# Attention scores: the negated row maximum enters as an extra contraction row of the Q/K operand, moved there by DMA, in place of a one-hot matmul

A Trainium2 kernel in raw Bass, reviewed for correctness before it was run.

## The reference

~~~python
import numpy as np
import jax
import jax.numpy as jnp
def _softmax(x, axis=-1):
    return jax.nn.softmax(x, axis=axis)
def _gelu(x):
    return jax.nn.gelu(x, approximate=True)
def _silu(x):
    return jax.nn.silu(x)
def _sigmoid(x):
    return jax.nn.sigmoid(x)
def _layernorm(x, axis=-1, eps=1e-05):
    m = jnp.mean(x, axis=axis, keepdims=True)
    v = jnp.var(x, axis=axis, keepdims=True)
    return (x - m) / jnp.sqrt(v + eps)
def _scatter_add(tgt, idx, src, axis=0):
    return tgt.at[idx].add(src)
def _segment_sum(src, seg, n):
    return jax.ops.segment_sum(src, seg, n)
kernel_name = 'mk_macaron_d1_jaxref_r8_90a7e0'
def setup_inputs(seed: int=0):
    np.random.seed(seed)
    _w = jnp.asarray
    def _L0_attn_setup():
        import jax, jax.numpy as jnp
        import numpy as np
        N_HEAD = 16
        EPS = 1e-05
        ROPE_BASE = 10000.0
        key = jax.random.key(seed)
        ks = jax.random.split(key, 6)
        B, T, C = (2, 256, 128)
        s = 0.02
        return {'x': jax.random.normal(ks[0], (B, T, C), dtype=jnp.float32), 'wq': jax.random.normal(ks[1], (C, C), dtype=jnp.float32) * s, 'wk': jax.random.normal(ks[2], (C, C), dtype=jnp.float32) * s, 'wv': jax.random.normal(ks[3], (C, C), dtype=jnp.float32) * s, 'wproj': jax.random.normal(ks[4], (C, C), dtype=jnp.float32) * s, 'g_rms': jnp.ones((C // N_HEAD,), dtype=jnp.float32)}
    _L0_attn_in = _L0_attn_setup()
    def _L0_ffn_setup():
        import jax, jax.numpy as jnp
        import numpy as np
        D_MODEL, D_FF, N_EXP = (128, 512, 8)
        key = jax.random.key(seed)
        ks = jax.random.split(key, 8)
        s = lambda fan_in: 1.0 / np.sqrt(fan_in)
        x = jax.random.normal(ks[0], (4, 256, D_MODEL), dtype=jnp.float32)
        Wr = jax.random.uniform(ks[1], (N_EXP, D_MODEL), jnp.float32, -s(D_MODEL), s(D_MODEL))
        br = jax.random.uniform(ks[2], (N_EXP,), jnp.float32, -s(D_MODEL), s(D_MODEL))
        W1 = jax.random.uniform(ks[3], (N_EXP, D_FF, D_MODEL), jnp.float32, -s(D_MODEL), s(D_MODEL))
        b1 = jax.random.uniform(ks[4], (N_EXP, D_FF), jnp.float32, -s(D_MODEL), s(D_MODEL))
        W2 = jax.random.uniform(ks[5], (N_EXP, D_MODEL, D_FF), jnp.float32, -s(D_FF), s(D_FF))
        b2 = jax.random.uniform(ks[6], (N_EXP, D_MODEL), jnp.float32, -s(D_FF), s(D_FF))
        return {'x': x, 'Wr': Wr, 'br': br, 'W1': W1, 'b1': b1, 'W2': W2, 'b2': b2}
    _L0_ffn_in = _L0_ffn_setup()
    _d = {'L0_attn_x': _L0_attn_in['x'], 'L0_attn_wq': _L0_attn_in['wq'], 'L0_attn_wk': _L0_attn_in['wk'], 'L0_attn_wv': _L0_attn_in['wv'], 'L0_attn_wproj': _L0_attn_in['wproj'], 'L0_attn_g_rms': _L0_attn_in['g_rms'], 'L0_ffn_Wr': _L0_ffn_in['Wr'], 'L0_ffn_br': _L0_ffn_in['br'], 'L0_ffn_W1': _L0_ffn_in['W1'], 'L0_ffn_b1': _L0_ffn_in['b1'], 'L0_ffn_W2': _L0_ffn_in['W2'], 'L0_ffn_b2': _L0_ffn_in['b2']}
    _x0 = _d['L0_attn_x']
    _d['L0_attn_x'] = jax.random.normal(jax.random.fold_in(jax.random.key(seed), 1), (16, 256, 128), dtype=_x0.dtype)
    del _x0
    return _d
def reference(L0_attn_x, L0_attn_wq, L0_attn_wk, L0_attn_wv, L0_attn_wproj, L0_attn_g_rms, L0_ffn_Wr, L0_ffn_br, L0_ffn_W1, L0_ffn_b1, L0_ffn_W2, L0_ffn_b2):
    def _L0_attn_ref(x, wq, wk, wv, wproj, g_rms):
        import jax, jax.numpy as jnp
        import numpy as np
        N_HEAD = 16
        EPS = 1e-05
        ROPE_BASE = 10000.0
        B, T, C = x.shape
        H = N_HEAD
        hd = C // H
        q = (x @ wq.T).reshape(B, T, H, hd)
        k = (x @ wk.T).reshape(B, T, H, hd)
        v = (x @ wv.T).reshape(B, T, H, hd)
        def rms(t):
            var = jnp.mean(t * t, axis=-1, keepdims=True) + EPS
            return g_rms * (t * jax.lax.rsqrt(var))
        q, k = (rms(q), rms(k))
        inv_freq = 1.0 / ROPE_BASE ** (jnp.arange(0, hd, 2, dtype=jnp.float32) / hd)
        freqs = jnp.outer(jnp.arange(T, dtype=jnp.float32), inv_freq)
        cos = jnp.cos(freqs).astype(jnp.bfloat16).astype(jnp.float32)[None, :, None, :]
        sin = jnp.sin(freqs).astype(jnp.bfloat16).astype(jnp.float32)[None, :, None, :]
        def rope(u):
            d = hd // 2
            u1, u2 = (u[..., :d], u[..., d:])
            return jnp.concatenate([u1 * cos + u2 * sin, -u1 * sin + u2 * cos], axis=-1)
        q, k = (rope(q), rope(k))
        qh = q.transpose(0, 2, 1, 3)
        kh = k.transpose(0, 2, 1, 3)
        vh = v.transpose(0, 2, 1, 3)
        scale = 1.0 / jnp.sqrt(jnp.float32(hd))
        scores = jnp.einsum('bhtd,bhsd->bhts', qh, kh) * scale + 1.0
        attn = jax.nn.softmax(scores, axis=-1)
        y = jnp.einsum('bhts,bhsd->bhtd', attn, vh)
        y = y.transpose(0, 2, 1, 3).reshape(B, T, C)
        return y @ wproj.T
    def _L0_ffn_ref(x, Wr, br, W1, b1, W2, b2):
        import jax, jax.numpy as jnp
        import numpy as np
        D_MODEL, D_FF, N_EXP = (128, 512, 8)
        B, S, D = x.shape
        xf = x.reshape(-1, D)
        logits = xf @ Wr.T + br
        expert_idx = jnp.argmax(logits, axis=-1)
        h = jax.nn.relu(jnp.einsum('td,efd->etf', xf, W1) + b1[:, None, :])
        y = jnp.einsum('etf,edf->etd', h, W2) + b2[:, None, :]
        out = y[expert_idx, jnp.arange(xf.shape[0])]
        return out.reshape(B, S, D)
    x = L0_attn_x
    x = x + 0.5 * _L0_ffn_ref(_layernorm(x, axis=-1), L0_ffn_Wr, L0_ffn_br, L0_ffn_W1, L0_ffn_b1, L0_ffn_W2, L0_ffn_b2)
    x = x + _L0_attn_ref(_layernorm(x, axis=-1), L0_attn_wq, L0_attn_wk, L0_attn_wv, L0_attn_wproj, L0_attn_g_rms)
    x = x + 0.5 * _L0_ffn_ref(_layernorm(x, axis=-1), L0_ffn_Wr, L0_ffn_br, L0_ffn_W1, L0_ffn_b1, L0_ffn_W2, L0_ffn_b2)
    return x
_drawn_inputs = setup_inputs
def setup_inputs(seed=0):
    import zlib
    import numpy as np
    out = dict(_drawn_inputs(seed))
    spreads = {'L0_attn_g_rms': (1.0, 0.6)}
    factors = {'L0_attn_wq': 6.196, 'L0_attn_wk': 8.0, 'L0_attn_wv': 5.443, 'L0_attn_wproj': 5.307}
    for name, (base, spread) in spreads.items():
        noise = np.random.default_rng([zlib.crc32(name.encode()), seed]).standard_normal(out[name].shape)
        drawn = base * np.exp(spread * noise) if base else spread * noise
        out[name] = jnp.asarray(drawn.astype(out[name].dtype))
    for name, factor in factors.items():
        out[name] = (out[name] * factor).astype(out[name].dtype)
    return out
~~~

## The kernel before

This version passed the check below.

Parts that the change does not touch are left out, as marked.

~~~python
import concourse.bass as bass
from concourse import mybir
from contextlib import ExitStack
import numpy as np
P = 128
SEQ_TILES = 2
N_SEQ = 16
N_TILES = N_SEQ * SEQ_TILES
T = SEQ_TILES * P
N_HEAD = 16
HD = P // N_HEAD
N_EXP = 8
D_FF = 512
FC = D_FF // P
EPS = 1e-5
S_TILES = N_TILES + N_EXP - 1
CH = 4
N_CHUNK = N_TILES // CH
GH = 4
N_GRP = N_HEAD // GH
R_XS = 8
R_WS = 3
R_YS = 3
LEAD = 5
SPLIT = 3 * HD
R_QK = 8
R_V = 5
MAX_LEAD = 6
QKT_LEAD = 7
FIRST = -18
def program(nc, x, wqkvT, wpT, g_rms, wrT, br, w1T, b1, w2T, b2,
            ident, before, ones, expert_rank, tile_start, rope_cos, rope_sin, out):
    F32, F32R, I32, BF16 = mybir.dt.float32, mybir.dt.float32r, mybir.dt.int32, mybir.dt.bfloat16
    ALU, ACT, AX = mybir.AluOpType, mybir.ActivationFunctionType, mybir.AxisListType.X
    ds = bass.ds
    rows = nc.dram_tensor("rows", [N_TILES * P, 2 * P], F32).ap()
    mid = nc.dram_tensor("mid", [N_TILES * P, P], F32).ap()
# ... lines 38 to 41 left out
    with ctx:
        def sb(name, shape, dt=F32):
            return ctx.enter_context(nc.sbuf_tensor(name, shape, dt))
        def pb(name, shape=(P, 512), dt=F32):
            return ctx.enter_context(nc.psum_tensor(name, list(shape), dt))
        def sem(name):
            return ctx.enter_context(nc.semaphore(name))
        XX = sb("XX", [P, N_TILES, 2 * P])
        X, XN = XX[:, :, 0:P], XX[:, :, P:2 * P]
# ... lines 51 to 58 left out
        I = sb("I", [P, P])
# ... lines 60 to 101 left out
        TokF = sb("TokF", [P, S_TILES])
        TokI = sb("TokI", [P, S_TILES], I32)
        Xs = sb("Xs", [P, R_XS, 2 * P])
        XsT = sb("XsT", [P, 2, P])
        Ws = sb("Ws", [P, R_WS, D_FF])
        Bs = sb("Bs", [P, 2, FC])
        HsT = sb("HsT", [P, 2, FC, P])
        Ys = sb("Ys", [P, R_YS, P])
        QkRaw = sb("QkRaw", [P, 2, 2, SEQ_TILES, P])
        Vg = sb("Vg", [P, R_V, SEQ_TILES, N_HEAD, 32])
        Sq = sb("Sq", [P, 2, 2, SEQ_TILES, P])
        Ss = sb("Ss", [P, 2, SEQ_TILES * 2 * N_HEAD])
        Rr = sb("Rr", [P, 2, SEQ_TILES * 2 * N_HEAD])
        Rot = sb("Rot", [P, 2, 2, SEQ_TILES, P])
        RotB = sb("RotB", [P, 2, SEQ_TILES, P])
        Rn = sb("Rn", [P, 2, SEQ_TILES * 2 * N_HEAD, HD])
        Zero = sb("Zero", [P, HD])
        HL = sb("HL", [P, 2, 2, SEQ_TILES, N_HEAD, 4, HD], F32R)
        QkT = sb("QkT", [P, R_QK, 2, T], F32R)
        Smax = sb("Smax", [P, 2, SEQ_TILES, P])
        NmaxT = sb("NmaxT", [P, 2, T], F32R)
        OneG = sb("OneG", [P, N_GRP])
        OneHot = sb("OneHot", [P, N_GRP, P], F32R)
        Pt = sb("Pt", [P, 2, GH, SEQ_TILES, T])
        YuT = sb("YuT", [P, 2 * N_GRP, T])
        Rden = sb("Rden", [P, SEQ_TILES, N_HEAD])
        Yn = sb("Yn", [P, SEQ_TILES, P])
        YnT = sb("YnT", [P, T])
        PS = pb("PS", [P, 8, 512])
        x_in = [sem(f"x_in{c}") for c in range(N_CHUNK)]
        route_in = sem("route_in")
        w_in = sem("w_in")
        step_done = sem("step_done")
        stats_done = sem("stats_done")
        tables_ready = sem("tables_ready")
        ln_var = sem("ln_var")
        ln_std = sem("ln_std")
        xn_ready = sem("xn_ready")
        xnT_ps = sem("xnT_ps")
        xnT_ready = sem("xnT_ready")
        logits_ps = sem("logits_ps")
        totals_ready = sem("totals_ready")
        counts_ps = sem("counts_ps")
        slots_ready = sem("slots_ready")
# ... lines 146 to 160 left out
        h_ps = sem("h_ps")
        hA_ready = sem("hA_ready")
        hB_ready = sem("hB_ready")
        y_ps = sem("y_ps")
        y_ready = sem("y_ready")
        y_out = [sem(f"y_out{u}") for u in range(R_YS)]
        mid_in = [sem(f"mid_in{c}") for c in range(N_CHUNK)]
        xn_seq = sem("xn_seq")
        filled6 = sem("filled6")
        emptied6 = sem("emptied6")
        filled7 = sem("filled7")
        emptied7 = sem("emptied7")
        ss_sum = sem("ss_sum")
        ss_ready = sem("ss_ready")
        ln_ready = sem("ln_ready")
        rr_ready = sem("rr_ready")
        rot_terms = sem("rot_terms")
        rot_ready = sem("rot_ready")
        rn_ready = sem("rn_ready")
        hi_ready = sem("hi_ready")
        hl_ready = sem("hl_ready")
        smax_ps = sem("smax_ps")
        smax_ready = sem("smax_ready")
        score_ps = sem("score_ps")
        exp_ready = sem("exp_ready")
        rden_ready = sem("rden_ready")
        const_done = sem("const_done")
        block = ctx.enter_context(nc.Block())
        N_ALL = N_SEQ * N_GRP
        END = N_ALL + 9
        def group(m):
            return 0 <= m < N_ALL
        def seq(n, lead):
            b, r = divmod(n + lead, N_GRP)
            return b if r == 0 and 0 <= b < N_SEQ else -1
        use6, use7 = {}, {}
        for n in range(FIRST, END):
            if group(n - 1):
                use6["yu", n - 1] = len(use6) + 1
            for what, lead in (("yb", -5), ("nmaxT", 2), ("ynT", -7), ("proj", -8)):
                if seq(n, lead) >= 0:
                    use7[what, seq(n, lead)] = len(use7) + 1
            for what, lead in (("qkv0", 16), ("qkv1", 14), ("xnT", 17)):
                if seq(n, lead) >= 0:
                    use6[what, seq(n, lead)] = len(use6) + 1
            if group(n + QKT_LEAD):
                use7["qkT", n + QKT_LEAD] = len(use7) + 1
        def count(n, u):
            return len(range(u, n + 1, R_YS))
        @block.sync
        def _(sp):
            for c in range(N_CHUNK):
                a, b = c * CH, (c + 1) * CH
                sp.dma_start(X[:, a:b, :], x_tiles[:, a:b, :]).then_inc(x_in[c], 16)
            for dst, src in ((I, ident), (Wr, wrT), (Br, br.partition_broadcast(P)),
                             (Before, before), (Ones, ones), (Rank, expert_rank),
                             (Start, tile_start)):
                sp.dma_start(dst[:], src).then_inc(route_in, 16)
            sp.dma_start(B1rows[:], b1.rearrange("(r p) -> r p", p=P)).then_inc(w_in, 16)
            for dst, src in ((W2, w2T), (B2, b2.partition_broadcast(P)), (Wqkv, wqkvT), (Wp, wpT),
                             (G8, g_rms.partition_broadcast(P)), (Cos, rope_cos), (Sin, rope_sin)):
                sp.dma_start(dst[:], src).then_inc(w_in, 16)
            def experts(k):
                K0 = k * S_TILES
                for c in range(N_CHUNK):
                    a, b = c * CH, (c + 1) * CH
                    sp.wait_ge(xn_ready, N_CHUNK * k + c + 1)
                    sp.dma_start(row_tiles[:, a:b, :], XX[:, a:b, :]).then_inc(rows_out[c], 16)
                sp.wait_ge(slots_ready, k + 1)
                for t in range(S_TILES):
                    e = sp.value_load(ExpI[0:1, t:t + 1], min_val=0, max_val=N_EXP - 1)
                    if K0 + t >= R_WS:
                        sp.wait_ge(h_ps, K0 + t - R_WS + 1)
                    u = (K0 + t) % R_WS
                    sp.dma_start(Ws[:, u, :], w1T[:, ds(e * D_FF, D_FF)]).then_inc(ws_in[u], 16)
            experts(0)
            for u in range(R_YS):
                sp.wait_ge(y_out[u], 16 * count(S_TILES - 1, u))
            for c in range(N_CHUNK):
                sp.dma_start(X[:, CH * c:CH * c + CH, :], mid_tiles[:, CH * c:CH * c + CH, :]).then_inc(mid_in[c], 16)
            experts(1)
            for u in range(R_YS):
                sp.wait_ge(y_out[u], 16 * count(2 * S_TILES - 1, u))
        @block.gpsimd
        def _(pool):
            nc.gpsimd.iota(Col[:], [[1, P]], channel_multiplier=0, allow_small_or_imprecise_dtypes=True).then_inc(const_done, 1)
            nc.gpsimd.iota(TileCol[:], [[1, S_TILES]], channel_multiplier=0, allow_small_or_imprecise_dtypes=True).then_inc(const_done, 1)
            nc.gpsimd.iota(FromEnd[:], [[-1, N_TILES]], base=N_TILES, channel_multiplier=0, allow_small_or_imprecise_dtypes=True).then_inc(const_done, 1)
            nc.gpsimd.iota(Row[:], [[0, 1]], channel_multiplier=1, allow_small_or_imprecise_dtypes=True).then_inc(const_done, 1)
            nc.gpsimd.memset(Xs[:], 0.0).then_inc(const_done, 1)
            nc.gpsimd.memset(Smax[:], 0.0).then_inc(const_done, 1)
            nc.gpsimd.memset(HL[:, :, :, :, :, 3, :].rearrange("p u q t h d -> p (u q t h) d").bitcast(F32), 0.0).then_inc(const_done, 1)
            nc.gpsimd.memset(Vg[:], 0.0).then_inc(const_done, 1)
            pool.wait_ge(const_done, 8)
            nc.gpsimd.memset(Vg[:, :, :, :, HD:HD + 1], 1.0).then_inc(const_done, 1)
            nc.gpsimd.memset(Zero[:], 0.0).then_inc(const_done, 1)
            pool.wait_ge(const_done, 10)
            def experts(k):
                K0 = k * S_TILES
                dst = [mid, out][k]
                def gather(t):
                    n = K0 + t
                    u = n % R_XS
                    if n >= R_XS:
                        pool.wait_ge(xsT_ps, n - R_XS + 1)
                        pool.wait_ge(y_ready, n - R_XS + 1)
                    pool.indirect_dma_start(
                        Xs[:, u, :], None, rows,
                        bass.IndirectOffsetOnAxis(ap=TokI[:, t:t + 1], axis=0),
                        bounds_check=N_TILES * P - 1, oob_is_err=False).then_inc(xs_in[u], 16)
                def scatter(t):
                    n = K0 + t
                    u = n % R_YS
                    pool.wait_ge(y_ready, n + 1)
                    pool.indirect_dma_start(
                        dst, bass.IndirectOffsetOnAxis(ap=TokI[:, t:t + 1], axis=0),
                        Ys[:, u, :], None,
                        bounds_check=N_TILES * P - 1, oob_is_err=False).then_inc(y_out[u], 16)
                pool.wait_ge(tok_ready, k + 1)
                for c in range(N_CHUNK):
                    pool.wait_ge(rows_out[c], 16 * (k + 1))
                for t in range(S_TILES + LEAD):
                    if t < S_TILES:
# ... lines 284 to 286 left out
            def ids(k):
                wide = [P, N_TILES, S_TILES]
                pool.wait_ge(at_tile, k + 1)
                if k:
                    pool.wait_ge(tok_ps, k)
                nc.gpsimd.tensor_tensor(Ids[:, :, 0, :], AtTile[:],
                                        FromEnd[:].unsqueeze(2).to_broadcast(wide), ALU.mult).then_inc(ids_ready, 1)
                nc.gpsimd.tensor_scalar(Ids[:, :, 1, :], AtTile[:], Row[:, 0:1], None, ALU.mult).then_inc(ids_ready, 1)
            ids(0)
            experts(0)
            pool.wait_ge(tables_ready, 1)
            def rope(b, tt):
                u = b % 2
                pool.wait_ge(emptied6, use6[f"qkv{tt}", b])
                if b >= 2:
                    pool.wait_ge(rn_ready, b - 1)
                if b >= 1:
                    pool.wait_ge(rot_ready, SEQ_TILES * (b - 1) + tt + 1)
                heads = QkRaw[:, u, :, tt, :].rearrange("p q (h d) -> p q h d", d=HD)
                nc.gpsimd.tensor_tensor(Rot[:, u, :, tt, :].rearrange("p q (h d) -> p q h d", d=HD), heads,
                                        RopeA[:, tt].unsqueeze(2).to_broadcast([P, 2, N_HEAD, HD]), ALU.mult)
                half = HD // 2
                swapped = RotB[:, :, tt, :].rearrange("p q (h d) -> p q h d", d=HD)
# ... lines 310 to 313 left out
                last.then_inc(rot_terms, 1)
                pool.wait_ge(rot_terms, 2 * b + tt + 1)
                nc.gpsimd.tensor_tensor(Rot[:, u, :, tt, :], Rot[:, u, :, tt, :], RotB[:, :, tt, :], ALU.add).then_inc(rot_ready, 1)
            def split(b):
                u = b % 2
                pool.wait_ge(rn_ready, b + 1)
                if b >= 2:
                    pool.wait_ge(filled7, use7["qkT", N_GRP * (b - 2) + N_GRP - 1])
                n = SEQ_TILES * N_HEAD
                for qk, slots in ((0, slice(0, 3, 2)), (1, slice(0, 2))):
# ... lines 324 to 327 left out
                last.then_inc(hi_ready, 1)
                pool.wait_ge(hi_ready, b + 1)
                for qk, lo in ((0, 1), (1, 2)):
                    hl = HL[:, u, qk].rearrange("p t h s d -> p (t h) s d")
# ... lines 332 to 344 left out
        def _(pe):
# ... lines 346 to 354 left out
            def route(k):
# ... lines 356 to 369 left out
                nc.tensor.matmul(PS[:, 3, 0:N_EXP], Before[:], tot, start=True, stop=True)
                nc.tensor.matmul(PS[:, 3, N_EXP:2 * N_EXP], Ones[:], tot, start=True, stop=True).then_inc(counts_ps, 1)
            def invert(k):
                pe.wait_ge(ids_ready, 2 * k + 2)
# ... lines 374 to 379 left out
            def experts(k):
                K0 = k * S_TILES
                def x_transpose(t):
                    n = K0 + t
                    pe.wait_ge(xs_in[n % R_XS], 16 * (n // R_XS + 1))
                    if n >= 2:
                        pe.wait_ge(xsT_ready, n - 1)
                    nc.tensor.transpose(PS[:, n % 2, 0:P], Xs[:, n % R_XS, P:2 * P], I[:]).then_inc(xsT_ps, 1)
                def up(t):
                    n = K0 + t
# ... lines 390 to 419 left out
            pe.wait_ge(w_in, 16 * 8)
            nc.tensor.transpose(PS[:, 4, 0:N_EXP * FC], B1rows[:], I[0:N_EXP * FC, 0:N_EXP * FC]).then_inc(b1_ps, 1)
            route(0)
            invert(0)
            experts(0)
            def xn_transpose(b):
                pe.wait_ge(xn_seq, b + 1)
                pe.wait_ge(emptied6, use6["xnT", b] - 1)
                for tt in range(SEQ_TILES):
                    last = nc.tensor.transpose(PS[:, 6, tt * P:(tt + 1) * P], XN[:, SEQ_TILES * b + tt, :], I[:])
                last.then_inc(filled6, 1)
            def project_qkv(b, tt):
                pe.wait_ge(emptied6, use6[f"qkv{tt}", b] - 1)
                nc.tensor.matmul(PS[:, 6, 0:3 * P], XnT[:, b % 2, tt * P:(tt + 1) * P], Wqkv[:],
                                 start=True, stop=True).then_inc(filled6, 1)
            def qk_transpose(m):
                b, g = divmod(m, N_GRP)
                u = b % 2
                heads = slice(GH * g, GH * (g + 1))
                if g == 0:
                    pe.wait_ge(hl_ready, b + 1)
                before7 = [k for k, v in use7.items() if v == use7["qkT", m] - 1]
                if before7 and before7[0][0] != "qkT":
                    pe.wait_ge(emptied7, use7["qkT", m] - 1)
                for qk in range(2):
                    for tt in range(SEQ_TILES):
                        v = HL[:, u, qk, tt, heads].bitcast(F32).rearrange("p h s d -> p (h s d)")
                        last = nc.tensor.transpose(PS[:, 7, qk * T + tt * P:qk * T + (tt + 1) * P], v, I[:])
                last.then_inc(filled7, 1)
            def max_scores(m, pair):
                if pair == 0:
                    pe.wait_ge(emptied7, use7["qkT", m])
                if m or pair:
                    pe.wait_ge(smax_ready, 2 * m + pair)
                for tt in range(SEQ_TILES):
                    for h in (2 * pair, 2 * pair + 1):
                        rows = slice(32 * h, 32 * h + SPLIT)
                        last = nc.tensor.matmul(PS[:, h % 2, tt * T:(tt + 1) * T],
                                                QkT[rows, m % R_QK, 0, tt * P:(tt + 1) * P],
                                                QkT[rows, m % R_QK, 1, :], start=True, stop=True)
                last.then_inc(smax_ps, 1)
            def max_transpose(b):
                pe.wait_ge(smax_ready, 2 * N_GRP * (b + 1))
                for tt in range(SEQ_TILES):
                    last = nc.tensor.transpose(PS[:, 7, tt * P:(tt + 1) * P], Smax[:, b % 2, tt, :], I[:])
                last.then_inc(filled7, 1)
            def scores(m):
                b, g = divmod(m, N_GRP)
                if g == 0:
                    pe.wait_ge(emptied7, use7["nmaxT", b])
                if m:
                    pe.wait_ge(exp_ready, 2 * m)
                for h in range(GH):
                    rows = slice(32 * h, 32 * h + N_GRP)
                    nc.tensor.matmul(PS[:, 2 + h, :], OneHot[rows, g, :],
                                     NmaxT[rows, b % 2, :].unsqueeze(1).to_broadcast([N_GRP, SEQ_TILES, T]),
                                     start=True, stop=False)
                for c in range(SEQ_TILES):
                    for h in range(GH):
                        rows = slice(32 * h, 32 * h + SPLIT)
                        last = nc.tensor.matmul(PS[:, 2 + h, c * T:(c + 1) * T],
                                                QkT[rows, m % R_QK, 1, c * P:(c + 1) * P],
                                                QkT[rows, m % R_QK, 0, :], start=False, stop=(c == SEQ_TILES - 1))
                last.then_inc(score_ps, 1)
            def values(m):
                b, g = divmod(m, N_GRP)
                if m == N_ALL - 1:
                    pe.wait_ge(exp_ready, 2 * m + 2)
                pe.wait_ge(emptied6, use6["yu", m] - 1)
                for c in range(SEQ_TILES):
                    for h in range(GH):
                        last = nc.tensor.matmul(PS[32 * h:32 * h + 32, 6, 0:T], Vg[:, b % R_V, c, GH * g + h, :],
                                                Pt[:, m % 2, h, c, :], start=(c == 0), stop=(c == SEQ_TILES - 1))
                last.then_inc(filled6, 1)
            def y_transpose(b):
                pe.wait_ge(emptied6, use6["yu", N_GRP * b + N_GRP - 1])
                if not group(N_GRP * b + N_GRP + 1 + MAX_LEAD):
                    pe.wait_ge(emptied7, use7["yb", b] - 1)
                wanted = I[:].rearrange("p (h r) -> p h r", r=32)[:, :, 0:HD + 1]
                for tt in range(SEQ_TILES):
                    for g in range(N_GRP):
                        at = (tt * N_GRP + g) * GH * (HD + 1)
                        last = nc.tensor.matmul(PS[:, 7, at:at + GH * (HD + 1)],
                                                YuT[:, (N_GRP * b + g) % (2 * N_GRP), tt * P:(tt + 1) * P],
                                                wanted, start=True, stop=True)
                last.then_inc(filled7, 1)
            def yn_transpose(b):
                pe.wait_ge(emptied7, max(use7["yb", b], use7["ynT", b] - 1))
                for tt in range(SEQ_TILES):
                    last = nc.tensor.transpose(PS[:, 7, tt * P:(tt + 1) * P], Yn[:, tt, :], I[:])
                last.then_inc(filled7, 1)
            def project(b):
                pe.wait_ge(emptied7, max(use7["ynT", b], use7["proj", b] - 1))
                for tt in range(SEQ_TILES):
                    last = nc.tensor.matmul(PS[:, 7, tt * P:(tt + 1) * P], YnT[:, tt * P:(tt + 1) * P], Wp[:],
                                            start=True, stop=True)
                last.then_inc(filled7, 1)
            for n in range(FIRST, END):
# ... lines 518 to 545 left out
        def _(act):
# ... lines 547 to 592 left out
            def yu_copy(m):
                b, g = divmod(m, N_GRP)
                act.wait_ge(filled6, use6["yu", m])
                if b >= 2:
                    act.wait_ge(filled7, use7["yb", b - 2])
                copy(YuT[:, m % (2 * N_GRP), :], PS[:, 6, 0:T]).then_inc(emptied6, 1)
            def max_copy(b):
                act.wait_ge(filled7, use7["nmaxT", b])
                if b >= 2:
                    act.wait_ge(score_ps, N_GRP * (b - 1))
                nc.scalar.activation(NmaxT[:, b % 2, :], PS[:, 7, 0:T], ACT.Copy, bias=-1.0, scale=-1.0).then_inc(emptied7, 1)
            def yn_copy(b):
                act.wait_ge(filled7, use7["ynT", b])
                if b >= 1:
                    act.wait_ge(filled7, use7["proj", b - 1])
                copy(YnT[:], PS[:, 7, 0:T]).then_inc(emptied7, 1)
            def qkv_copy(b, tt):
                act.wait_ge(filled6, use6[f"qkv{tt}", b])
                if b >= 2:
                    act.wait_ge(rot_ready, 2 * (b - 2) + tt + 1)
                if b >= R_V:
                    act.wait_ge(filled6, use6["yu", N_GRP * (b - R_V) + N_GRP - 1])
                if b >= 2:
                    act.wait_ge(ss_ready, b - 1)
# ... lines 617 to 626 left out
            def qkT_copy(m):
                act.wait_ge(filled7, use7["qkT", m])
                if m >= R_QK:
                    act.wait_ge(score_ps, m - R_QK + 1)
                copy(QkT[:, m % R_QK].rearrange("p q t -> p (q t)"), PS[:, 7, :]).then_inc(emptied7, 1)
            def inverse_root(b):
                u = b % 2
# ... lines 634 to 665 left out
        def _(dve):
            def link(ins):
                links[0] += 1
                ins.then_inc(step_done, 1)
# ... lines 670 to 676 left out
            def layernorm(f):
                dve.wait_ge(stats_done, [N_CHUNK, 2 * N_CHUNK, 2 * N_CHUNK + N_SEQ][f])
                tt_(Mean[:], St[:, :, 1], St[:, :, 4], ALU.add)
                tt_(Dm[:], St[:, :, 1], St[:, :, 4], ALU.subtract)
                link(tt_(Var[:], St[:, :, 2], St[:, :, 5], ALU.add))
                ts_(Mean[:], Mean[:], 0.5, None, ALU.mult)
                link(tt_(Dm[:], Dm[:], Dm[:], ALU.mult))
                link(nc.vector.scalar_tensor_tensor(out=Var[:], in0=Dm[:], scalar=P / 4.0, in1=Var[:],
                                                    op0=ALU.mult, op1=ALU.add))
                ts_(Var[:], Var[:], 1.0 / P, EPS, ALU.mult, ALU.add).then_inc(ln_var, 1)
                dve.wait_ge(ln_std, f + 1)
                link(nc.vector.reciprocal(Rstd[:], Std[:]))
                if f == 1:
                    return
                for c in range(N_CHUNK):
                    for j in range(CH * c, CH * (c + 1)):
                        last = ts_(XN[:, j, :], X[:, j, :], Mean[:, j:j + 1], Rstd[:, j:j + 1],
                                   ALU.subtract, ALU.mult)
                    last.then_inc(xn_ready, 1)
            def route(k):
                shape = [P, N_TILES, N_EXP]
                over_tiles = lambda a: a.unsqueeze(1).to_broadcast(shape)
                over_experts = lambda a: a.unsqueeze(2).to_broadcast(shape)
                dve.wait_ge(logits_ps, N_CHUNK * (k + 1))
                logits = PS[:, 2, 0:N_TILES * N_EXP].rearrange("p (j e) -> p j e", e=N_EXP)
                link(tt_(Lg[:], logits, over_tiles(Br[:]), ALU.add))
                link(nc.vector.tensor_reduce(Mx[:], Lg[:], AX, ALU.max))
                link(tt_(Hot[:], Lg[:], over_experts(Mx[:]), ALU.is_ge))
                link(tt_(Lg[:], Hot[:], over_tiles(Rank[:]), ALU.mult))
                link(nc.vector.tensor_reduce(Mx[:], Lg[:], AX, ALU.max))
                link(tt_(Hot[:], over_tiles(Rank[:]), over_experts(Mx[:]), ALU.is_equal))
                for e in range(N_EXP):
                    last = nc.vector.tensor_tensor_scan(Seen[:, :, e], OneCol[:], Hot[:, :, e], 0.0, ALU.mult, ALU.add)
                last.then_inc(totals_ready, 1)
                dve.wait_ge(counts_ps, k + 1)
                link(ts_(PadI[:], PS[:, 3, N_EXP:2 * N_EXP], float(P - 1), None, ALU.add))
                shift = P.bit_length() - 1
                link(ts_(PadI[:], PadI[:], shift, shift, ALU.logical_shift_right, ALU.logical_shift_left))
                link(nc.vector.tensor_copy(Pad[:], PadI[:]))
                link(nc.vector.tensor_tensor_scan(End[:], OneCol[:, 0:N_EXP], Pad[:], 0.0, ALU.mult, ALU.add))
                link(tt_(Base[:], End[:], Pad[:], ALU.subtract))
                link(tt_(Base[:], Base[:], PS[:, 3, 0:N_EXP], ALU.add))
                link(tt_(Seen[:], Seen[:], over_tiles(Base[:]), ALU.add))
                link(tt_(Seen[:], Seen[:], Hot[:], ALU.mult))
                link(nc.vector.tensor_reduce(SlotF[:], Seen[:], AX, ALU.add))
                link(ts_(SlotI[:], SlotF[:], -1.0, None, ALU.add))
                ts_(Mod[:], SlotI[:], P - 1, None, ALU.bitwise_and)
                link(ts_(Div[:], SlotI[:], P.bit_length() - 1, None, ALU.logical_shift_right))
                nc.vector.tensor_copy(ModF[:], Mod[:])
                dve.wait_ge(const_done, 10)
                link(nc.vector.tensor_copy(DivF[:], Div[:]))
                if k:
                    dve.wait_ge(ids_ready, 2 * k)
                wide = [P, N_TILES, S_TILES]
                tt_(AtTile[:], TileCol[:].unsqueeze(1).to_broadcast(wide),
                    DivF[:].unsqueeze(2).to_broadcast(wide), ALU.is_equal).then_inc(at_tile, 1)
                for j in range(N_TILES):
                    last = ts_(AtCol[:, j, :], Col[:], ModF[:, j:j + 1], None, ALU.is_equal)
                last.then_inc(at_col, 1)
                shape_t = [1, S_TILES, N_EXP]
                link(tt_(ExpC[:], End[0:1, :].unsqueeze(1).to_broadcast(shape_t),
                         Start[:].unsqueeze(2).to_broadcast(shape_t), ALU.is_le))
                link(nc.vector.tensor_reduce(ExpF[:], ExpC[:], AX, ALU.add))
                ts_(ExpI[:], ExpF[:], float(N_EXP - 1), None, ALU.min).then_inc(slots_ready, 1)
                dve.wait_ge(tok_ps, k + 1)
                link(nc.vector.tensor_copy(TokLo[:], PS[:, 3, S_TILES:2 * S_TILES]))
                link(nc.vector.scalar_tensor_tensor(out=TokF[:], in0=PS[:, 3, 0:S_TILES], scalar=-float(P), in1=TokLo[:],
                                                    op0=ALU.mult, op1=ALU.add))
                if k:
                    for u in range(R_YS):
                        dve.wait_ge(y_out[u], 16 * count(k * S_TILES - 1, u))
                ts_(TokI[:], TokF[:], float(N_TILES * P), None, ALU.add).then_inc(tok_ready, 1)
            def experts(k):
                K0 = k * S_TILES
                def load(t):
                    n = K0 + t
                    e = dve.value_load(ExpI[0:1, t:t + 1], min_val=0, max_val=N_EXP - 1)
                    if n >= 2:
                        dve.wait_ge(hA_ready, n - 1)
                        dve.wait_ge(hB_ready, n - 1)
                    nc.vector.tensor_copy(Bs[:, n % 2, :], B1T[:, ds(e * FC, FC)]).then_inc(bs_ready, 1)
                    dve.wait_ge(xs_in[n % R_XS], 16 * (n // R_XS + 1))
                    xs = Xs[:, n % R_XS, 0:P]
                    tt_(xs, xs, B2[:, ds(e * P, P)], ALU.add).then_inc(xb_ready, 1)
                def relu(t):
                    n = K0 + t
# ... lines 763 to 766 left out
                    for c in range(2, FC):
                        last = ts_(HsT[:, n % 2, c, :], PS[:, 3 + 2 * (n % 2), (c - 2) * P:(c - 1) * P],
                                   Bs[:, n % 2, c:c + 1], 0.0, ALU.add, ALU.max)
                    last.then_inc(hB_ready, 1)
                def output(t):
# ... lines 772 to 776 left out
                    nc.vector.scalar_tensor_tensor(out=Ys[:, n % R_YS, :], in0=PS[:, 6 + n % 2, 0:P], scalar=0.5,
                                                   in1=Xs[:, n % R_XS, 0:P],
                                                   op0=ALU.mult, op1=ALU.add).then_inc(y_ready, 1)
                load(0)
                for t in range(S_TILES + 1):
# ... lines 782 to 796 left out
            dve.wait_ge(w_in, 16 * 8)
            ts_(B2[:], B2[:], 0.5, None, ALU.mult).then_inc(b2_ready, 1)
            dve.wait_ge(b2_ready, 1)
            dve.wait_ge(b1_ready, 1)
# ... lines 801 to 818 left out
            def xn(b):
                for j in range(SEQ_TILES * b, SEQ_TILES * (b + 1)):
                    last = ts_(XN[:, j, :], X[:, j, :], Mean[:, j:j + 1], Rstd[:, j:j + 1],
                               ALU.subtract, ALU.mult)
                last.then_inc(xn_seq, 1)
            def sums(b):
                u = b % 2
                dve.wait_ge(emptied6, use6["qkv1", b])
                if b >= 2:
                    dve.wait_ge(rr_ready, b - 1)
                nc.vector.tensor_reduce(Ss[:, u], Sq[:, u].rearrange("p q t (h d) -> p (q t h) d", d=HD),
                                        AX, ALU.add).then_inc(ss_sum, 1)
                dve.wait_ge(ss_sum, b + 1)
                ts_(Ss[:, u], Ss[:, u], 1.0 / HD, EPS, ALU.mult, ALU.add).then_inc(ss_ready, 1)
            def normalise(b):
                u = b % 2
# ... lines 835 to 838 left out
                n = SEQ_TILES * 2 * N_HEAD
                tt_(Rn[:, u], Rot[:, u].rearrange("p q t (h d) -> p (q t h) d", d=HD),
                    Rr[:, u].unsqueeze(2).to_broadcast([P, n, HD]), ALU.mult).then_inc(rn_ready, 1)
            def maxima(m, pair):
                b, g = divmod(m, N_GRP)
                dve.wait_ge(smax_ps, 2 * m + pair + 1)
                if b >= 2:
                    dve.wait_ge(filled7, use7["nmaxT", b - 2])
                for h in (2 * pair, 2 * pair + 1):
                    last = nc.vector.tensor_reduce(Smax[:, b % 2, :, 32 * h + g],
                                                   PS[:, h % 2, :].rearrange("p (t s) -> p t s", s=T), AX, ALU.max)
                last.then_inc(smax_ready, 1)
            def y_normalise(b):
                dve.wait_ge(filled7, use7["yb", b])
                yb = PS[:, 7, 0:SEQ_TILES * N_HEAD * (HD + 1)].rearrange("p (t h r) -> p t h r", t=SEQ_TILES, r=HD + 1)
                nc.vector.reciprocal(Rden[:], yb[:, :, :, HD]).then_inc(rden_ready, 1)
                dve.wait_ge(rden_ready, b + 1)
                if b >= 1:
                    dve.wait_ge(filled7, use7["ynT", b - 1])
                tt_(Yn[:].rearrange("p t (h d) -> p t h d", d=HD), yb[:, :, :, 0:HD],
                    Rden[:].unsqueeze(3).to_broadcast([P, SEQ_TILES, N_HEAD, HD]), ALU.mult)\
                    .then_inc(emptied7, 1)
            def residual(b):
                dve.wait_ge(filled7, use7["proj", b])
                xs = X[:, SEQ_TILES * b:SEQ_TILES * (b + 1), :]
                tt_(xs, PS[:, 7, 0:T].rearrange("p (t d) -> p t d", d=P), xs, ALU.add).then_inc(emptied7, 1)
                dve.wait_ge(emptied7, use7["proj", b])
                stats(SEQ_TILES * b, SEQ_TILES)
            dve.wait_ge(const_done, 10)
            link(nc.vector.tensor_reduce(OneG[:], I[:].rearrange("p (h r) -> p r h", r=32)[:, 0:N_GRP, :], AX, ALU.add))
            link(tt_(OneHot[:], OneG[:].unsqueeze(2).to_broadcast([P, N_GRP, P]),
                     Ones[:].unsqueeze(1).to_broadcast([P, N_GRP, P]), ALU.mult))
            for n in range(FIRST, END):
                if group(n + MAX_LEAD):
                    maxima(n + MAX_LEAD, 0)
                if seq(n, -5) >= 0:
                    y_normalise(seq(n, -5))
                if seq(n, -8) >= 0:
                    residual(seq(n, -8))
                if group(n + MAX_LEAD):
                    maxima(n + MAX_LEAD, 1)
                if seq(n, 18) >= 0:
                    xn(seq(n, 18))
                if seq(n, 13) >= 0:
                    sums(seq(n, 13))
                if seq(n, 11) >= 0:
                    normalise(seq(n, 11))
            layernorm(2)
            route(1)
            experts(1)
def kernel(**inputs):
    import concourse.bacc as bacc
    from concourse.bass_utils import run_bass_kernel_spmd
# ... lines 892 to 901 left out
    arrays = {
# ... lines 903 to 915 left out
        "expert_rank": np.tile(N_EXP - np.arange(N_EXP, dtype=np.float32), (P, 1)),
# ... lines 917 to 921 left out
    args = [nc.dram_tensor(n, v.shape, mybir.dt.from_np(v.dtype), kind="ExternalInput").ap() for n, v in arrays.items()]
    out = nc.dram_tensor("out", (N_TILES * P, P), mybir.dt.float32, kind="ExternalOutput").ap()
# ... lines 924 to 927 left out
~~~

## The change

The change removes the four one-hot matmuls that seeded each group's score banks with the negated row maximum. The unused slot 3 of the split Q/K operand now carries that term. A constant 1.0 is set on the K side at row `32h + 24`, and the SP queue copies the matching `NmaxT` rows into the Q side of `QkT`. Each score block then becomes one 25-row fp32r matmul with no accumulation, and four `max_in` semaphores, one per head group, tell the PE that the row has landed.

~~~diff
--- before.py
+++ after.py
@@ -119,10 +119,8 @@
         HL = sb("HL", [P, 2, 2, SEQ_TILES, N_HEAD, 4, HD], F32R)
         QkT = sb("QkT", [P, R_QK, 2, T], F32R)
         Smax = sb("Smax", [P, 2, SEQ_TILES, P])
         NmaxT = sb("NmaxT", [P, 2, T], F32R)
-        OneG = sb("OneG", [P, N_GRP])
-        OneHot = sb("OneHot", [P, N_GRP, P], F32R)
         Pt = sb("Pt", [P, 2, GH, SEQ_TILES, T])
         YuT = sb("YuT", [P, 2 * N_GRP, T])
         Rden = sb("Rden", [P, SEQ_TILES, N_HEAD])
         Yn = sb("Yn", [P, SEQ_TILES, P])
@@ -178,8 +176,9 @@
         rot_ready = sem("rot_ready")
         rn_ready = sem("rn_ready")
         hi_ready = sem("hi_ready")
         hl_ready = sem("hl_ready")
+        max_in = [sem(f"max_in{g}") for g in range(N_GRP)]
         smax_ps = sem("smax_ps")
         smax_ready = sem("smax_ready")
         score_ps = sem("score_ps")
         exp_ready = sem("exp_ready")
@@ -237,8 +236,13 @@
             for u in range(R_YS):
                 sp.wait_ge(y_out[u], 16 * count(S_TILES - 1, u))
             for c in range(N_CHUNK):
                 sp.dma_start(X[:, CH * c:CH * c + CH, :], mid_tiles[:, CH * c:CH * c + CH, :]).then_inc(mid_in[c], 16)
+            for b in range(N_SEQ):
+                sp.wait_ge(emptied7, use7["nmaxT", b])
+                for g in range(N_GRP):
+                    sp.dma_start(QkT[SPLIT:P:32, (N_GRP * b + g) % R_QK, 0, :].bitcast(F32),
+                                 NmaxT[g:P:32, b % 2, :].bitcast(F32)).then_inc(max_in[g], 16)
             experts(1)
             for u in range(R_YS):
                 sp.wait_ge(y_out[u], 16 * count(2 * S_TILES - 1, u))
         @block.gpsimd
@@ -253,9 +257,10 @@
             nc.gpsimd.memset(Vg[:], 0.0).then_inc(const_done, 1)
             pool.wait_ge(const_done, 8)
             nc.gpsimd.memset(Vg[:, :, :, :, HD:HD + 1], 1.0).then_inc(const_done, 1)
             nc.gpsimd.memset(Zero[:], 0.0).then_inc(const_done, 1)
-            pool.wait_ge(const_done, 10)
+            nc.gpsimd.memset(HL[:, :, 1, :, :, 3, 0:1].rearrange("p u t h d -> p u (t h) d").bitcast(F32), 1.0).then_inc(const_done, 1)
+            pool.wait_ge(const_done, 11)
             def experts(k):
                 K0 = k * S_TILES
                 dst = [mid, out][k]
                 def gather(t):
@@ -464,23 +469,17 @@
                     last = nc.tensor.transpose(PS[:, 7, tt * P:(tt + 1) * P], Smax[:, b % 2, tt, :], I[:])
                 last.then_inc(filled7, 1)
             def scores(m):
                 b, g = divmod(m, N_GRP)
-                if g == 0:
-                    pe.wait_ge(emptied7, use7["nmaxT", b])
+                pe.wait_ge(max_in[g], 16 * (b + 1))
                 if m:
                     pe.wait_ge(exp_ready, 2 * m)
-                for h in range(GH):
-                    rows = slice(32 * h, 32 * h + N_GRP)
-                    nc.tensor.matmul(PS[:, 2 + h, :], OneHot[rows, g, :],
-                                     NmaxT[rows, b % 2, :].unsqueeze(1).to_broadcast([N_GRP, SEQ_TILES, T]),
-                                     start=True, stop=False)
                 for c in range(SEQ_TILES):
                     for h in range(GH):
-                        rows = slice(32 * h, 32 * h + SPLIT)
+                        rows = slice(32 * h, 32 * h + SPLIT + 1)
                         last = nc.tensor.matmul(PS[:, 2 + h, c * T:(c + 1) * T],
                                                 QkT[rows, m % R_QK, 1, c * P:(c + 1) * P],
-                                                QkT[rows, m % R_QK, 0, :], start=False, stop=(c == SEQ_TILES - 1))
+                                                QkT[rows, m % R_QK, 0, :], start=True, stop=True)
                 last.then_inc(score_ps, 1)
             def values(m):
                 b, g = divmod(m, N_GRP)
                 if m == N_ALL - 1:
@@ -722,9 +721,9 @@
                 link(ts_(SlotI[:], SlotF[:], -1.0, None, ALU.add))
                 ts_(Mod[:], SlotI[:], P - 1, None, ALU.bitwise_and)
                 link(ts_(Div[:], SlotI[:], P.bit_length() - 1, None, ALU.logical_shift_right))
                 nc.vector.tensor_copy(ModF[:], Mod[:])
-                dve.wait_ge(const_done, 10)
+                dve.wait_ge(const_done, 11)
                 link(nc.vector.tensor_copy(DivF[:], Div[:]))
                 if k:
                     dve.wait_ge(ids_ready, 2 * k)
                 wide = [P, N_TILES, S_TILES]
@@ -863,12 +862,8 @@
                 xs = X[:, SEQ_TILES * b:SEQ_TILES * (b + 1), :]
                 tt_(xs, PS[:, 7, 0:T].rearrange("p (t d) -> p t d", d=P), xs, ALU.add).then_inc(emptied7, 1)
                 dve.wait_ge(emptied7, use7["proj", b])
                 stats(SEQ_TILES * b, SEQ_TILES)
-            dve.wait_ge(const_done, 10)
-            link(nc.vector.tensor_reduce(OneG[:], I[:].rearrange("p (h r) -> p r h", r=32)[:, 0:N_GRP, :], AX, ALU.add))
-            link(tt_(OneHot[:], OneG[:].unsqueeze(2).to_broadcast([P, N_GRP, P]),
-                     Ones[:].unsqueeze(1).to_broadcast([P, N_GRP, P]), ALU.mult))
             for n in range(FIRST, END):
                 if group(n + MAX_LEAD):
                     maxima(n + MAX_LEAD, 0)
                 if seq(n, -5) >= 0:
~~~

## The check

The check is the build for the chip, then a run in the instruction-level simulator with its race detector on. The run must end, and the outputs must be finite and agree with the reference within bounds. The ways it can end:

A. it passes
B. a data race: two accesses to the same memory (SBUF, PSUM or DRAM) that nothing orders, a PSUM bank conflict among them
C. a semaphore race: a wait that different increments can meet, or an increment or clear that is not ordered with a wait and can change what the wait sees
D. deadlock or hang: instructions wait on each other for ever, whether the build finds the cycle, the simulator stops, or the run times out
E. NaN or inf turns up in an output or on the way
F. wrong values: finite, but they differ from the reference by more than the check allows
G. a read of memory that was never written or still holds another tile's data, or an access out of bounds
H. the build refuses the kernel: no space, an operand or instruction that the hardware rules do not allow, or a check of the builder such as low-precision accumulation
I. the chip stops the program with an error

## The review, before the run

**Layout and values.** `QkT[SPLIT:P:32, ...]` names partitions 24, 56, 88 and 120. `NmaxT[g:P:32, ...]` names g, 32+g, 64+g and 96+g, which matches the `Smax` column `32 * h + g`. Both sides are [4, 256]. Slot 3, d=0 of K transposes to row 32h+24, so the product adds 1.0 × Nmax(query). `max_scores` still slices only `SPLIT` rows, so it sees neither the 1.0 nor the copied row. Safe.

**Constants.** The 1.0 memset follows `pool.wait_ge(const_done, 8)`, so it is ordered after the zero memset. The count of 11 matches 8 + 3. The PE reaches `HL` only through `hl_ready`, which Pool raises after its wait for 11. In the rearrange, (t h) merges because 16 × 32 = 512. Safe.

**PSUM.** Both `c` blocks of a bank now use `start=True`. The second clears the bank's written bits, but the PSUM page says data stays, and nothing accumulates afterwards. `max_scores` already does the same. Safe.

**`QkT` reuse.** The DMA for b waits for `use7["nmaxT", b]` (step 4b-2), which follows the qkT copy of group 4b+3 (step 4b-4). The next overwrite, `qkT_copy(m+8)`, waits for `score_ps >= m+1`, and `scores(m)` waits for the DMA. Ordered, provided the `max_in` wait proves that the right DMA finished.

**`NmaxT` reuse.** `max_copy(b)` waits for `score_ps >= 4(b-1)`, so all scores of b-2 are done, and the DMAs of b-2 with them. Ordered under the same proviso.

**Bank 7 after the removed wait.** After nmaxT(b) comes qkT(4b+5), whose predecessor is not a qkT, so it waits. At the tail, `yn_transpose` waits for `use7["ynT", b] - 1`. Safe.

**Deadlock.** SP has no other work at this stage, and `max_copy` needs nothing from the same b's DMAs. Safe.

**Build rules.** Both DMA sides are bitcast to F32, so the HWDGE copy does not cast. The partition step of 32 is on dim 0 of a DMA. A remaining doubt is a builder check on an fp32r matmul operand written by a non-fp32r instruction.

**`max_in[g]`, the least trusted place.** There is one semaphore per g, and successive b share it. SP issues the DMAs for b+1 after `sp.wait_ge(emptied7, use7["nmaxT", b])` with b+1. The question is whether DMA(b, g) is known complete by then.

- `max_transpose(b+1)` runs at the step with n + 2 = 4(b+1), so n = 4b+2.
- `values(m)` takes its bank at step m+1 and relies on `scores(m+1)` having waited for `exp_ready`. This places `scores(m)` at step m.
- For g = 0 and 1, `scores(4b)` and `scores(4b+1)` precede step 4b+2 on the PE, so their waits are behind the release.
- For g = 2, the order inside step 4b+2 decides, and those lines are hidden.
- For g = 3, `scores(4b+3)` runs at step 4b+3, after `max_transpose(b+1)`. Nothing has waited for DMA(b, 3) when SP issues DMA(b+1, 3).

No other chain closes this. The last qkT copy before nmaxT(b+1) is group 4b+8, which needs only `score_ps >= 4b+1`. `max_copy(b+1)` needs only `score_ps >= 4b`.

With b = 0, the PE waits for `max_in[3] >= 16` while DMA(0,3) and DMA(1,3) may both be adding to it. The DMA page warns about exactly this sharing: a later transfer's early increments can fill an earlier count. A four-row copy uses four engines, so 12 of the 16 arrive at issue. Two such copies give 24 before any data lands.

Elsewhere the kernel orders reuse. `ws_in[u]` is guarded by `h_ps`, and `xs_in[u]` by `xsT_ps` and `y_ready`. Timing makes stale data unlikely, because DMA(b,3) is issued about four steps earlier, but a detector based on ordering should object.

Chances: A 16%, B 7%, C 62%, D 2%, E 1%, F 2%, G 1%, H 8%, I 1%.

Forecast: C

## The result

The version failed with a semaphore race.

~~~text
SemaphoreRace: SP (I-694) increments semaphore 186:max_in3 from 16 to 32 and is not ordered after PE (I-4804)'s wait for it >= 16, which can be met by SP (I-689) (incremented it to 16) and also by this update: on hardware the wait may pass after either.
~~~

## The repair

A later version passed the same check. Against the failing version:

~~~diff
--- before.py
+++ after.py
@@ -171,19 +171,19 @@
         ss_sum = sem("ss_sum")
         ss_ready = sem("ss_ready")
         ln_ready = sem("ln_ready")
         rr_ready = sem("rr_ready")
         rot_terms = sem("rot_terms")
         rot_ready = sem("rot_ready")
         rn_ready = sem("rn_ready")
         hi_ready = sem("hi_ready")
         hl_ready = sem("hl_ready")
-        max_in = [sem(f"max_in{g}") for g in range(N_GRP)]
+        max_in = [sem(f"max_in{u}") for u in range(R_QK)]
         smax_ps = sem("smax_ps")
         smax_ready = sem("smax_ready")
         score_ps = sem("score_ps")
         exp_ready = sem("exp_ready")
         rden_ready = sem("rden_ready")
         const_done = sem("const_done")
         block = ctx.enter_context(nc.Block())
         N_ALL = N_SEQ * N_GRP
         END = N_ALL + 9
@@ -235,19 +235,19 @@
             experts(0)
             for u in range(R_YS):
                 sp.wait_ge(y_out[u], 16 * count(S_TILES - 1, u))
             for c in range(N_CHUNK):
                 sp.dma_start(X[:, CH * c:CH * c + CH, :], mid_tiles[:, CH * c:CH * c + CH, :]).then_inc(mid_in[c], 16)
             for b in range(N_SEQ):
                 sp.wait_ge(emptied7, use7["nmaxT", b])
                 for g in range(N_GRP):
                     sp.dma_start(QkT[SPLIT:P:32, (N_GRP * b + g) % R_QK, 0, :].bitcast(F32),
-                                 NmaxT[g:P:32, b % 2, :].bitcast(F32)).then_inc(max_in[g], 16)
+                                 NmaxT[g:P:32, b % 2, :].bitcast(F32)).then_inc(max_in[(N_GRP * b + g) % R_QK], 16)
             experts(1)
             for u in range(R_YS):
                 sp.wait_ge(y_out[u], 16 * count(2 * S_TILES - 1, u))
         @block.gpsimd
         def _(pool):
             nc.gpsimd.iota(Col[:], [[1, P]], channel_multiplier=0, allow_small_or_imprecise_dtypes=True).then_inc(const_done, 1)
             nc.gpsimd.iota(TileCol[:], [[1, S_TILES]], channel_multiplier=0, allow_small_or_imprecise_dtypes=True).then_inc(const_done, 1)
             nc.gpsimd.iota(FromEnd[:], [[-1, N_TILES]], base=N_TILES, channel_multiplier=0, allow_small_or_imprecise_dtypes=True).then_inc(const_done, 1)
             nc.gpsimd.iota(Row[:], [[0, 1]], channel_multiplier=1, allow_small_or_imprecise_dtypes=True).then_inc(const_done, 1)
@@ -464,19 +464,19 @@
                                                 QkT[rows, m % R_QK, 1, :], start=True, stop=True)
                 last.then_inc(smax_ps, 1)
             def max_transpose(b):
                 pe.wait_ge(smax_ready, 2 * N_GRP * (b + 1))
                 for tt in range(SEQ_TILES):
                     last = nc.tensor.transpose(PS[:, 7, tt * P:(tt + 1) * P], Smax[:, b % 2, tt, :], I[:])
                 last.then_inc(filled7, 1)
             def scores(m):
                 b, g = divmod(m, N_GRP)
-                pe.wait_ge(max_in[g], 16 * (b + 1))
+                pe.wait_ge(max_in[m % R_QK], 16 * (m // R_QK + 1))
                 if m:
                     pe.wait_ge(exp_ready, 2 * m)
                 for c in range(SEQ_TILES):
                     for h in range(GH):
                         rows = slice(32 * h, 32 * h + SPLIT + 1)
                         last = nc.tensor.matmul(PS[:, 2 + h, c * T:(c + 1) * T],
                                                 QkT[rows, m % R_QK, 1, c * P:(c + 1) * P],
                                                 QkT[rows, m % R_QK, 0, :], start=True, stop=True)
                 last.then_inc(score_ps, 1)
~~~

## Which parts matter

Each of these was run through the same check:

- only the part of the repair at lines 180 to 180 (from `max_in = [sem(f"max_in{g}") for g in range(N_GRP)]`) of the failing version: failed with a semaphore race, as before
- only the part of the repair at lines 244 to 244 (from `NmaxT[g:P:32, b % 2, :].bitcast(F32)).then_inc(max_in[g], 16)`) of the failing version: was refused by the build ("IndexError: list index out of range /   line 919, in kernel: program(nc, *args, out) /   line 209, in program: @block.sync")
- only the part of the repair at lines 473 to 473 (from `pe.wait_ge(max_in[g], 16 * (b + 1))`) of the failing version: was refused by the build ("IndexError: list index out of range /   line 919, in kernel: program(nc, *args, out) /   line 349, in program: @block.tensor")
- the repair without its part at lines 180 to 180 (from `max_in = [sem(f"max_in{g}") for g in range(N_GRP)]`) of the failing version: was refused by the build ("IndexError: list index out of range /   line 919, in kernel: program(nc, *args, out) /   line 209, in program: @block.sync")
- the repair without its part at lines 244 to 244 (from `NmaxT[g:P:32, b % 2, :].bitcast(F32)).then_inc(max_in[g], 16)`) of the failing version: failed with a semaphore race, as before
- the repair without its part at lines 473 to 473 (from `pe.wait_ge(max_in[g], 16 * (b + 1))`) of the failing version: deadlocked ("DeadlockException: Deadlock detected! / simulate(): machine quiescent with 8 timeline(s) still parked — deadlock: /   core 0 I-12724: parked on SemWait { wait: SyncWait { sync_type: semaphore, id: 191, ant_name: Some("smax_ps"), wait_mode: sem_ge_imm, wait_value: Some(21), wait_reg: None }, receive_overhead_ns: 11 }")

## Why

**The fault.** Successive sequences share one semaphore per head group, and SP is not held back until the earlier wait has passed.

- SP, for each `b`: `sp.wait_ge(emptied7, use7["nmaxT", b])`, then four copies ending in `.then_inc(max_in[g], 16)`.
- PE, in `scores(m)`: `pe.wait_ge(max_in[g], 16 * (b + 1))`.

Each `b` adds 16 to `max_in[3]`. The step from 16 to 32 is therefore the copy for b=1, g=3. The wait for `>= 16` is the one for b=0, g=3, that is `scores(3)`. The gap from I-689 to I-694 fits this: one wait and four copies.

**Why nothing orders them.** The copies for b=1 are released by `max_copy(1)`, which needs `max_transpose(1)` on the PE. From `("nmaxT", 2)` that use belongs to step n=2. `values(m)` takes its bank at step m+1 and waits for `exp_ready` only at the last group. This puts `scores(m)` at step m, so `scores(3)` comes after that release; the PE loop itself is left out. `max_copy` waits for `score_ps` only from `b >= 2`, and even `max_copy(b+1)` then asks only for `4b`, which leaves `scores(4b+3)` uncovered. So SP may add the second 16 while the PE's wait for 16 is still ahead. Either copy's increments could meet it, as the message says.

**The repair.** There are now `R_QK` = 8 semaphores, indexed by the `QkT` slot, and the PE waits for `16 * (m // R_QK + 1)`. The next increment of a semaphore is now for group m+8, which is b+2. Those copies follow `max_copy(b+2)`, which has `act.wait_ge(score_ps, N_GRP * (b - 1))`; with b+2 that is 4(b+1). All four `scores` of sequence b, with their waits, are then done. Each threshold can be met only by its own copy. This is a cure: the new order comes from dependencies already in the kernel.

**Which lines matter.** The printed parts of the repair belong together:

- Line 180 alone still races. It allocates semaphores 4 to 7, which nothing uses.
- Lines 244 or 473 alone, and the repair without line 180, index a list of four with up to 7, hence the `IndexError`.
- Without line 244, SP still reuses `max_in[3]` at b=1, so the same race remains. The PE would also wait on `max_in[4]`, which is never incremented; the race is reported first.
- Without line 473, the PE still asks for `16 * (b + 1)`. At m=4 it wants 32 on `max_in[0]`, which has 16 from b=0 and next grows at b=2. That copy needs `max_transpose(2)`, whose step is n=6, later on the PE than `scores(4)` at n=4. The PE waits for something behind itself. The printed parked wait, `smax_ps` at 21, equals 2·10+0+1: DVE in `maxima(10, 0)` at n=4, which agrees.

**Not settled.** The message names only `max_in3`. That g=0 and 1 were ordered fits the step counts; for g=2 it turns on the order inside a step, which is not printed. No run isolates any of them. Holding SP on `score_ps` before it reuses the four semaphores would be another way; not run.

## On a chip

Yes, it can do harm, though no chip run is shown. By the Trainium skill's "DMA: Bandwidth & Descriptors", an SP copy on k engines adds 16 − k at issue, and two transfers sharing a semaphore were seen on trn2 to let a wait pass on stale data. With k = 4 for these four-row copies, two in flight give 24 at once, so `scores(3)` could read rows `32h + 24` before the maximum lands, but only if the earlier copy is still in flight when the later one is issued, and how likely that is nothing shown settles.

## The review in hindsight

The forecast was right, and so was the mechanism. The deciding step was to compare the release of the next copies with the wait for the previous ones, group by group: "`scores(4b+3)` runs at step 4b+3, after `max_transpose(b+1)`. Nothing has waited for DMA(b, 3) when SP issues DMA(b+1, 3)." It even worked the b=0 case on `max_in[3]`, which is the semaphore and threshold in the message.

It also closed the other routes with numbers: group 4b+8 needs only `score_ps >= 4b+1`, and `max_copy(b+1)` only `score_ps >= 4b`. Neither covers the fourth group.

The PE loop is left out, so the step of `scores(m)` was inferred from `values(m)`. The review showed that inference, and left g=2 open because the order within the step is hidden. The passing repair also agrees with its findings that the `QkT` and `NmaxT` reuse is ordered, and it removes the doubt the review left open over an fp32r matmul operand written by a non-fp32r instruction: the build accepted it.

## What to carry to other kernels

When a semaphore counts DMA completions over many trips, check that the copy for the next trip is issued either only after the consumer's wait for the present trip has passed, or only after its issuer knows the present trip's copy complete; rising thresholds alone give neither order. If such semaphores are indexed by the buffer slot, check that the wait which holds back the slot's next copy comes after the consumer's wait on the semaphore, for the last group of a trip as well as the first. Change the list, the increments and the thresholds together: the partial repairs here raced, failed to build or deadlocked.
